# A change to a kernel

A Trainium2 kernel in raw Bass for eight cores. Each change is traced through the code before it is run; then its result is given, and at the end why.

## The kernel

This version passes the check below. Parts that the changes do not touch are left out, as marked.

~~~python
import numpy as np
import concourse.bass as bass
from concourse import mybir
from contextlib import ExitStack
F32 = mybir.dt.float32
F16 = mybir.dt.float16
I32 = mybir.dt.int32
I16 = mybir.dt.int16
U8 = mybir.dt.uint8
ALU = mybir.AluOpType
ACT = mybir.ActivationFunctionType
AX = mybir.AxisListType
P = 128
CORES, B, S, D = 8, 2, 1024, 2048
TOK = 512
COLS = 1024
NT = TOK // P
KT = D // P
NC = 512
CH = D // NC
KP = 4
PIECES = KT // KP
OT = COLS // P
UNITS = 2 * OT
UI = D // 2
HALVES = 2 * NT
ROWS = 4
BANKS = 4
FILL = 4
WORDS = D // 32
LEVELS = 16
LEAVES = LEVELS // 2
SELECTS = LEAVES - 1
LAST = UNITS - 1
HALVED = (LAST - 1, LAST)
BATCHES = OT // 2
EPS = 1e-5
MID = 128.0
BIT0_AFTER = (1, 5, 9)
CENTRES_AFTER = {(2, 1): ((1, 2), (1, 3)), (2, 2): ((2, 0), (2, 1)), (2, 4): ((2, 2),), (2, 5): ((2, 3),),
                 (3, 2): ((3, 0), (3, 1)), (3, 4): ((3, 3),)}
POOL_ROWS = (6, 7)
ACT_SCALES = (0, 2, 4)
PAIRS = ((0, 1), (2, 3))
POOL_CENTRES = [piece for pieces in CENTRES_AFTER.values() for piece in pieces]
Y_BANKS = 2
FILL_AFTER = {0: 4, 2: 5, 5: 6, 8: 7, 10: 8, 13: 9, 16: 10, 19: 11, 22: 12, 25: 13, 27: 14, 28: 15}
X1_AFTER = {0: (2, 3), 2: (4, 5), 5: (6, 7)}
X1_OUT_AFTER = {4: (0, 1), 5: (2, 3), 7: (4, 5), 8: (6, 7)}
EARLY = 12
Y_AFTER = {6: 0, 7: 1, 9: 2, 10: 3, 12: 4, 13: 5}
NSCALE = 1024.0
BITS = 0x01010101
LEAF_ORDER = ((0, 0), (1, 1), (3, 2), (2, 3), (5, 4), (7, 5), (6, 6), (4, 7))
def act_leaves(n):
    return (0, 3, 1) if n >= 6 else (0, 1) if n == 3 else (0,)
def pool_leaves(n):
    return [i for i, _ in LEAF_ORDER if i not in act_leaves(n)]
def act_made(n, i):
    return sum(len(act_leaves(m)) for m in range(n)) + act_leaves(n)[::-1].index(i) + 1
def pool_made(n, i):
    return sum(len(pool_leaves(m)) for m in range(n)) + pool_leaves(n).index(i) + 1
class Count:
    def __init__(self):
        self.n = 0
    def tick(self):
        self.n += 1
        return self.n
def build(nc, x, ctx, par6, qplanes, lut4, bias, out):
    es = ExitStack()
    with es:
        def sb(name, shape, dt):
            return es.enter_context(nc.sbuf_tensor(name, shape, dt))
        def pb(name, shape, dt):
            return es.enter_context(nc.psum_tensor(name, shape, dt))
        def sem(name):
            return es.enter_context(nc.semaphore(name))
# ... lines 78 to 80 left out
        xs = sb("xs", [P, NT, D], F32)
        x1T = xs[:, :, UI:].rearrange("p t (o m) -> p t o m", m=TOK)
        area = sb("area", [P, 64 * 256], I32)
        ctx_st = area[:, 0:32 * 256].bitcast(F32).rearrange("p (j k n) -> p j k n", j=PIECES, k=KP)
        q2 = area[:, 32 * 256:].bitcast(F16).rearrange("p (s k n) -> p s k n", s=2, k=KT)
        q2_int = area[:, 32 * 256:].bitcast(I16).rearrange("p (s k n) -> p s k n", s=2, k=KT)
        nT = area[:, 0:32 * 256].bitcast(F16).rearrange("p (k e m) -> p k e m", k=KT, e=2)
        wT_upper = area[:, 32 * 256:].bitcast(F16).rearrange("p (o k e m) -> p o k e m", o=OT // 2, k=KT, e=2)
        rowq = area[:, 48 * 256:].bitcast(F16).rearrange("p (s n) -> p s n", s=HALVES)
        rowq_int = area[:, 48 * 256:].bitcast(I16).rearrange("p (s n) -> p s n", s=HALVES)
        q1_area = sb("q1_area", [P, 16 * 256], I32)
        q1T = q1_area[:, :].bitcast(F16).rearrange("p (t k m) -> p t k m", t=NT, k=KT)
        rown = q1_area[:, :].bitcast(F32).rearrange("p (s n) -> p s n", s=ROWS)
# ... lines 94 to 100 left out
        par = sb("par", [P, 6], F32)
        S1, Z1, S2, Z2 = range(4)
        der = sb("der", [P, 12], F32)
        RS1, RS2, TX, TF, ALPHA, C1, C2, CC1, CC2, SS, TFN = range(11)
        flag = sb("flag", [P, 1], I32)
        byte_bits = sb("byte_bits", [P, 8], I32)
        ident = sb("ident", [P, P], F16)
        ident32 = sb("ident32", [P, P], F32)
        ones = sb("ones", [P, NC], F16)
        c1m = sb("c1m", [P, 2, P], F16)
        c1k = sb("c1k", [P, 2, P], F16)
        c2m = sb("c2m", [P, 2, NC], F16)
        st1 = sb("st1", [P, NT, 4, 6], F32)
        sums = sb("sums", [P, 2, NT, CH], F32)
        unread = sb("unread", [P, NC], F16)
# ... lines 116 to 119 left out
        lq = sb("lq", [P, 2, NT], F32)
# ... lines 121 to 126 left out
        acc = pb("acc", [P, 4, NC], F32)
        acc_half = acc[:, :, :].bitcast(F16)
        tp = pb("tp", [P, 2, NC], F32)
# ... lines 130 to 138 left out
        bits_set = sem("bits_set")
        ident_zero, ident_ready, ones_ready = sem("ident_zero"), sem("ident_ready"), sem("ones_ready")
        cm_hi, cm_ready = sem("cm_hi"), sem("cm_ready")
        flag_ready, tanh_ready, der_ready, lut_ready = sem("flag_ready"), sem("tanh_ready"), sem("der_ready"), sem("lut_ready")
        var_ready, root_ready, ln_ready = sem("var_ready"), sem("root_ready"), sem("ln_ready")
        row_scaled, row_clipped = [sem("row_scaled_act"), sem("row_scaled_pool")], sem("row_clipped")
        q1_full, q1_out = sem("q1_full"), sem("q1_out")
        w_full, w_out = sem("w_full"), sem("w_out")
        n_full, n_hi, n_lo = sem("n_full"), sem("n_hi"), sem("n_lo")
        x1_full, x1_out = sem("x1_full"), sem("x1_out")
        ctx_scaled = sem("ctx_scaled")
        q2_ready = [[sem(f"q2_ready_{by}{j}") for j in range(PIECES)] for by in ("dve", "pool")]
        a_done, x1_added, x1_squared = sem("a_done"), sem("x1_added"), sem("x1_squared")
        shift_ready = sem("shift_ready")
        n_scaled = [sem("n_scaled_act"), sem("n_scaled_pool")]
# ... lines 154 to 158 left out
        def parts(n):
            return (slice(0, UI // 2), slice(UI // 2, UI)) if n in HALVED else (slice(0, UI),)
        def select_parts(n):
            return parts(n) if n == LAST else (slice(0, UI),)
        def split(n, v):
            return n + v + 1 + sum(m < n for m in HALVED)
        def first_leaf(n):
            return leaf[:, 0] if n % 2 == 0 else leaf0[:, 0]
        def wT(o):
            return wT_lower[:, o] if o < OT // 2 else wT_upper[:, o - OT // 2]
        def n_part(t, u, v, e):
            tiles = nT[:, :, e, t * P:(t + 1) * P].rearrange("p (s u) m -> p u s m", u=2)
            return tiles[:, u, FILL * v:FILL * v + FILL]
        def b0_bytes(n):
            o, h = n // 2, n % 2
            v = b0[:, (o // 2) % 2, o % 2, 4 * h:4 * h + 4].rearrange("p s w -> p (s w)")
            return v.bitcast(U8)
        def q2_piece(area, c, j):
            return area[:, c % 2, j * KP:(j + 1) * KP].rearrange("p k n -> p (k n)")
        def q2_bytes(c, j):
            return q2_piece(q2_int, c, j)[:, KP * NC // 2:].bitcast(U8)
        def ctx_piece(j):
            return ctx_st[:, j].rearrange("p k n -> p (k n)")
        block = es.enter_context(nc.Block())
        @block.sync
        def _(sp):
            sp.dma_start(par[:, :], par6.partition_broadcast(P)).then_inc(par_in, 16)
            sp.dma_start(lut[:, :, :], lut4.rearrange("(t p) v -> p t v", p=P)).then_inc(lut_in, 16)
            def load_planes(g):
                sp.dma_start(qw[:, g % 2].rearrange("p t b w -> p t (b w)"), q_v[:, 2 * g:2 * g + 2]).then_inc(qw_in[g % 2], 16)
            def load_ctx(c, j):
                if c:
                    sp.wait_ge(ctx_scaled, PIECES * (c - 1) + j + 1)
                sp.dma_start(ctx_st[:, j], ctx_v[:, j * KP:(j + 1) * KP, c * NC:(c + 1) * NC]).then_inc(ctx_in[j], 16)
            load_planes(0)
            for t in range(NT):
                sp.dma_start(xs[:, t], x_v[t]).then_inc(x_in[t], 16)
            for j in range(PIECES):
                load_ctx(0, j)
            sp.dma_start(bia[:, :], bias.rearrange("(t p) -> p t", p=P), allow_slow_non_contiguous=True).then_inc(bias_in, 16)
            load_planes(1)
            for c in range(1, CH):
                for j in range(PIECES):
                    load_ctx(c, j)
            for g in range(2, BATCHES):
                sp.wait_ge(masks_made, 4 * (g - 1))
                sp.wait_ge(b0_ready, g - 1)
                load_planes(g)
            for o in range(OT):
                if o < len(Y_AFTER):
                    sp.wait_ge(y_ready, o + 1)
                else:
                    sp.wait_ge(y_last, o - len(Y_AFTER) + 1)
                sp.dma_start(out[o * P:(o + 1) * P, :], o_st[:, o % 2]).then_inc(out_done[o % 2], 16)
            for s in range(2):
                sp.wait_ge(out_done[s], 16 * (OT // 2))
        @block.gpsimd
        def _(pool):
            G = nc.gpsimd
            pool.memset(byte_bits[:, 0:1], BITS).then_inc(bits_set, 1)
            pool.memset(ones[:, :], 1.0).then_inc(ones_ready, 1)
            pool.memset(ident[:, :], 0.0).then_inc(ident_zero, 1)
            pool.memset(ident32[:, :], 0.0).then_inc(ident_zero, 1)
            pool.wait_ge(ident_zero, 2)
            for eye in (ident, ident32):
                pool.affine_select(out=eye[:, :], in_=eye[:, :], compare_op=ALU.not_equal, fill=1.0, base=0,
                                   pattern=[[-1, P]], channel_multiplier=1).then_inc(ident_ready, 1)
            def w_low(n, v=0):
                pool.wait_ge(w_hi, split(n, v))
                part = parts(n)[v]
                G.tensor_tensor(w_hl[:, n % 2, 1, part], first_leaf(n)[:, part], w_hl[:, n % 2, 0, part], ALU.subtract).then_inc(w_lo, 1)
            def leaf_made(n, i):
                freed = dict(LEAF_ORDER)[i]
                if n:
                    pool.wait_ge(selected, SELECTS * (n - 1) + freed)
                G.tensor_scalar(leaf[:, i], b0_bytes(n), lutd[:, n // 2, i:i + 1], lut[:, n // 2, 2 * i:2 * i + 1],
                                ALU.mult, ALU.add).then_inc(pool_leaf_made, 1)
            def leaves(n):
                pool.wait_ge(b0_ready, n // 4 + 1)
                for a, i in enumerate(pool_leaves(n)):
                    leaf_made(n, i)
                    for c, j in CENTRES_AFTER.get((n, a), ()):
                        ctx_centre(c, j)
            def ctx_centre(c, j):
                pool.wait_ge(ctx_scaled, PIECES * c + j + 1)
                G.tensor_scalar(q2_piece(q2, c, j), q2_bytes(c, j), 1.0, -MID, ALU.mult, ALU.add).then_inc(q2_ready[1][j], 1)
            def scale(n):
                t, h = n // 2, n % 2
                G.tensor_scalar(rowq_int[:, n], xs[:, t, h * UI:(h + 1) * UI], lq[:, 0, t:t + 1], lq[:, 1, t:t + 1],
                                ALU.mult, ALU.add).then_inc(row_scaled[1], 1)
            def n_rows(n):
                t, u = n // 2, n % 2
                pool.wait_ge(ln_ready, 3 + t // 2)
                pool.wait_ge(n_full, 2 * (n - ROWS) + 2)
                G.tensor_scalar(rown[:, n % ROWS], xs[:, t, u * UI:(u + 1) * UI], lnx[:, 0, t:t + 1], lnx[:, 1, t:t + 1],
                                ALU.mult, ALU.add).then_inc(n_scaled[1], 1)
            def out_add(o):
                pool.wait_ge(y_scaled, o + 1)
                pool.wait_ge(x1_out, o + 1)
                G.tensor_tensor(o_st[:, o % 2], o_st[:, o % 2], x1T[:, o // 2, o % 2], ALU.add).then_inc(y_ready, 1)
            def zero_points():
                pool.wait_ge(der_ready, 1)
                pool.wait_ge(ones_ready, 1)
                for m, c in ((c1m, C1), (c2m, C2)):
                    width = m.shape[2]
                    G.tensor_scalar(m[:, 0], ones[:, 0:width], der[:, c:c + 1], None, ALU.mult).then_inc(cm_hi, 1)
                pool.wait_ge(cm_hi, 2)
                for m, c in ((c1m, C1), (c2m, C2)):
                    G.tensor_scalar(m[:, 1], m[:, 0], -1.0, der[:, c:c + 1], ALU.mult, ALU.add).then_inc(cm_hi, 1)
                pool.wait_ge(cm_hi, 4)
                G.tensor_scalar(c1k[:, :, :], c1m[:, :, :], float(KT), None, ALU.mult).then_inc(cm_ready, 1)
            pool.wait_ge(lut_ready, 1)
            leaves(0)
            pool.wait_ge(ln_ready, 1)
            scale(1)
            scale(3)
            zero_points()
            pool.wait_ge(ln_ready, 2)
            scale(5)
            scale(6)
            scale(7)
            leaves(1)
            for n in range(2, UNITS):
                w_low(n - 2)
# ... lines 283 to 293 left out
        def _(act):
            A = nc.scalar
            def root(n, t):
                act.wait_ge(var_ready, n)
                A.activation(ln[:, 1, t], ln[:, 0, t], ACT.Sqrt).then_inc(root_ready, 1)
            def leaves(n):
                if n >= UNITS:
                    return
                act.wait_ge(b0_ready, n // 4 + 1)
                for i in act_leaves(n)[::-1]:
                    if i == 0 and n >= 2:
                        act.wait_ge(w_lo, n - 1)
                    if i:
                        act.wait_ge(selected, SELECTS * (n - 1) + dict(LEAF_ORDER)[i])
                    A.activation(first_leaf(n) if i == 0 else leaf[:, i], b0_bytes(n), ACT.Identity,
                                 bias=lut[:, n // 2, 2 * i:2 * i + 1], scale=lutd[:, n // 2, i:i + 1]).then_inc(act_leaf_made, 1)
            def scale(n):
                t, h = n // 2, n % 2
                A.activation(rowq_int[:, n], xs[:, t, h * UI:(h + 1) * UI], ACT.Identity, bias=lq[:, 1, t:t + 1],
                             scale=lq[:, 0, t:t + 1]).then_inc(row_scaled[0], 1)
            def q1_copy(n):
                t, h = n // 2, n % 2
                act.wait_ge(q1_full, n + 1)
                A.activation(q1T[:, t, 8 * h:8 * h + 8].rearrange("p k m -> p (k m)"), acc_half[:, n % BANKS], ACT.Copy,
                             bias=-MID).then_inc(q1_out, 1)
            def ctx_scale(c, j):
                act.wait_ge(ctx_in[j], 16 * (c + 1))
                if c == 1:
                    act.wait_ge(q1_full, HALVES)
                if c >= 2:
                    act.wait_ge(a_done, NT * (c - 1))
                quantized = q2_bytes(c, j) if (c, j) in POOL_CENTRES else q2_piece(q2_int, c, j)
                A.activation(quantized, ctx_piece(j), ACT.Relu, bias=par[:, Z2:Z2 + 1], scale=der[:, RS2:RS2 + 1]).then_inc(ctx_scaled, 1)
            def x1_square(c, tiles=range(NT)):
                act.wait_ge(shift_ready, 2)
                for t in tiles:
                    act.wait_ge(x1_added, NT * c + t + 1)
                    if c or t:
                        act.wait_ge(x1_squared, NT * c + t)
                    A.activation(unread[:, :], xs[:, t, c * NC:(c + 1) * NC], ACT.Square, bias=shift[:, 0, t:t + 1],
                                 accum_out=sums[:, 1, t, c:c + 1]).then_inc(x1_squared, 1)
            def w_copy(n, halves=range(2)):
                o, h = n // 2, n % 2
                for v in halves:
                    act.wait_ge(w_full, 2 * n + v + 1)
                    k = 8 * h + 4 * v
                    A.activation(wT(o)[:, k:k + 4].rearrange("p k e m -> p (k e m)"), tph[:, v], ACT.Copy).then_inc(w_out, 1)
            def w_high(n, v=0):
                act.wait_ge(selected, SELECTS * (n + 1 + (v if n == LAST else 0)))
                if n >= 2:
                    act.wait_ge(w_full, 2 * (n - 2) + 2)
                part = parts(n)[v]
                A.activation(w_hl[:, n % 2, 0, part], first_leaf(n)[:, part], ACT.Copy).then_inc(w_hi, 1)
# ... lines 347 to 359 left out
            def y_scale(o):
                act.wait_ge(f_done, o + 1)
                if o >= 2:
                    act.wait_ge(out_done[o % 2], 16 * (o // 2))
                A.activation(o_st[:, o % 2], acc[:, o % Y_BANKS], ACT.Copy, scale=ro[:, 0, o:o + 1]).then_inc(y_scaled, 1)
            def x1_copy(o):
                act.wait_ge(x1_full, o + 1)
                A.activation(x1T[:, o // 2, o % 2], acc[:, Y_BANKS + o % 2], ACT.Identity, bias=ro[:, 1, o:o + 1]).then_inc(x1_out, 1)
            def n_rows(n):
                t, u = n // 2, n % 2
                act.wait_ge(ln_ready, 3 + t // 2)
                if n < ROWS:
                    act.wait_ge(a_done, NT * (CH - 1) + n + 1)
                else:
                    act.wait_ge(n_full, 2 * (n - ROWS) + 2)
                A.activation(rown[:, n % ROWS], xs[:, t, u * UI:(u + 1) * UI], ACT.Identity, bias=lnx[:, 1, t:t + 1],
                             scale=lnx[:, 0, t:t + 1]).then_inc(n_scaled[0], 1)
            def n_high(n):
                t, u = n // 2, n % 2
                for v in range(2):
                    g = 2 * n + v
                    act.wait_ge(n_full, g + 1)
                    A.activation(n_part(t, u, v, 0), acc[:, g % BANKS].rearrange("p (s m) -> p s m", s=FILL), ACT.Copy).then_inc(n_hi, 1)
            act.wait_ge(par_in, 16)
            A.activation(der[:, TX:TX + 2], par[:, 4:6], ACT.Tanh).then_inc(tanh_ready, 1)
            act.wait_ge(lut_ready, 1)
            leaves(0)
            root(1, slice(0, 2))
            act.wait_ge(ln_ready, 1)
            scale(0)
            scale(2)
            q1_copy(0)
            q1_copy(1)
            root(2, slice(2, 4))
            ctx_scale(0, 0)
            act.wait_ge(ln_ready, 2)
            scale(4)
            for n in range(2, HALVES):
                q1_copy(n)
            ctx_scale(0, 1)
            leaves(1)
            ctx_scale(0, 2)
            ctx_scale(0, 3)
            w_high(0)
            for j in range(PIECES):
                ctx_scale(1, j)
# ... lines 406 to 418 left out
            w_high(2)
            x1_square(2)
            leaves(4)
            x1_square(CH - 1, PAIRS[0])
            root(3, slice(0, 2))
            n_rows(0)
            n_rows(1)
            w_copy(2)
            w_high(3)
            x1_square(CH - 1, PAIRS[1])
            n_high(0)
            root(4, slice(2, 4))
            n_rows(2)
            leaves(5)
            n_high(1)
            n_rows(3)
            for n in range(2, HALVES):
                n_high(n)
                if n + 2 < HALVES and n + 2 not in POOL_ROWS:
                    n_rows(n + 2)
            act.wait_ge(bias_in, 16)
            for n in range(4, LAST - 1):
                unit_step(n)
# ... lines 442 to 448 left out
        def _(dve):
            V = nc.vector
            own = Count()
            def after(v):
                dve.wait_ge(dve_done, v)
            def step(inst):
                inst.then_inc(dve_done, 1)
                return own.tick()
            def col(i):
                return der[:, i:i + 1]
            dve.wait_ge(bits_set, 1)
            for n in range(1, 8):
                step(V.tensor_scalar(byte_bits[:, n:n + 1], byte_bits[:, 0:1], n, None, ALU.logical_shift_left))
            dve.wait_ge(par_in, 16)
            step(V.reciprocal(col(RS1), par[:, S1:S1 + 1]))
            step(V.reciprocal(col(RS2), par[:, S2:S2 + 1]))
            step(V.tensor_scalar(col(C1), par[:, Z1:Z1 + 1], -1.0, MID, ALU.mult, ALU.add))
            step(V.tensor_scalar(col(C2), par[:, Z2:Z2 + 1], -1.0, MID, ALU.mult, ALU.add))
            a = step(V.tensor_tensor(col(SS), par[:, S1:S1 + 1], par[:, S2:S2 + 1], ALU.mult))
            after(a)
            step(V.tensor_tensor(col(CC1), col(C1), col(C1), ALU.mult))
            a = step(V.tensor_tensor(col(CC2), col(C2), col(C2), ALU.mult))
            after(a)
            a = step(V.tensor_tensor(col(CC1), col(CC1), col(CC2), ALU.add))
            after(a)
            V.tensor_scalar(flag[:, :], col(CC1), 0.0, None, ALU.is_gt).then_inc(flag_ready, 1)
            dve.wait_ge(tanh_ready, 1)
            V.tensor_tensor(col(ALPHA), col(SS), col(TX), ALU.mult).then_inc(der_ready, 1)
            a = step(V.tensor_scalar(col(TFN), col(TF), 1.0 / NSCALE, None, ALU.mult))
            dve.wait_ge(lut_in, 16)
            a = step(V.tensor_reduce(rmax[:, 0], lut[:, :, :], AX.X, ALU.max, apply_absolute_value=True))
            after(a)
# ... lines 481 to 494 left out
            def bit0(g):
                dve.wait_ge(qw_in[g % 2], 16 * (g // 2 + 1))
                if g >= 2:
                    n = 4 * (g - 1) - 1
                    dve.wait_ge(pool_leaf_made, pool_made(n, pool_leaves(n)[-1]))
                    dve.wait_ge(act_leaf_made, act_made(n, act_leaves(n)[-1]))
                for s in range(8):
                    i = V.tensor_scalar(b0[:, g % 2, :, s], qw[:, g % 2, :, 0], s, BITS, ALU.logical_shift_right, ALU.bitwise_and)
                    if s < 7:
                        step(i)
                    else:
                        i.then_inc(b0_ready, 1)
            def unit(n):
                o, h = n // 2, n % 2
                if n:
                    dve.wait_ge(selected, SELECTS * n)
                words = qw[:, (o // 2) % 2, o % 2:o % 2 + 1, 1:4].rearrange("p a b w -> p b a w").broadcast_to([P, 3, 4, WORDS])
                bits = byte_bits[:, 4 * h:4 * h + 4].rearrange("p (a s c) -> p a s c", a=1, c=1).broadcast_to([P, 3, 4, WORDS])
                V.tensor_tensor(mk_words[:, :, :, :], words, bits, ALU.bitwise_and).then_inc(masks_made, 1)
                dve.wait_ge(masks_made, n + 1)
                yield
                L = [first_leaf(n), *(leaf[:, i] for i in range(1, LEAVES))]
                for v, part in enumerate(select_parts(n)):
                    yield from tree(n, L, part, SELECTS * (n + v))
            def tree(n, L, part, before):
                def made(i):
                    if i in act_leaves(n):
                        dve.wait_ge(act_leaf_made, act_made(n, i))
                    else:
                        dve.wait_ge(pool_leaf_made, pool_made(n, i))
                def choose(dst, bit, src, fresh=(), results=0):
                    for i in fresh:
                        made(i)
                    if results:
                        dve.wait_ge(selected, before + results)
                    V.copy_predicated(L[dst][:, part], mk_bytes[:, bit - 1, part], L[src][:, part]).then_inc(selected, 1)
# ... lines 531 to 544 left out
            def some(steps):
                for _ in range(steps):
                    next(selects)
            def units():
                for n in range(UNITS):
                    yield from unit(n)
                    if n in BIT0_AFTER:
                        bit0(1 + BIT0_AFTER.index(n))
            def x_stats(t):
                dve.wait_ge(x_in[t], 16)
                for j in range(4):
                    a = step(V.bn_stats(st1[:, t, j], xs[:, t, j * NC:(j + 1) * NC]))
                after(a)
                step(V.bn_aggr(mv[:, 0, t], st1[:, t].rearrange("p a n -> p (a n)")))
            def normal(w, n, t, between=lambda: None):
                after(own.n)
                V.tensor_scalar(ln[:, 0, t], mv[:, w, t, 1], EPS, None, ALU.add).then_inc(var_ready, 1)
                between()
                dve.wait_ge(root_ready, n)
                after(step(V.reciprocal(ln[:, 2, t], ln[:, 1, t])))
                after(step(V.tensor_tensor(ln[:, 3, t], ln[:, 2, t], ln[:, 2, t], ALU.mult)))
                after(step(V.tensor_tensor(ln[:, 3, t], ln[:, 3, t], ln[:, 0, t], ALU.mult)))
                after(step(V.tensor_scalar(ln[:, 3, t], ln[:, 3, t], -0.5, 1.5, ALU.mult, ALU.add)))
                after(step(V.tensor_tensor(ln[:, 3, t], ln[:, 3, t], ln[:, 2, t], ALU.mult)))
            def normal_q1(n, t):
                after(own.n)
                V.tensor_scalar(shift[:, 0, t], mv[:, 0, t, 0], -1.0, None, ALU.mult).then_inc(shift_ready, 1)
                normal(0, n, t)
                after(step(V.tensor_scalar(lq[:, 0, t], ln[:, 3, t], col(RS1), None, ALU.mult)))
                after(step(V.tensor_tensor(ln[:, 2, t], mv[:, 0, t, 0], lq[:, 0, t], ALU.mult)))
                V.tensor_scalar(lq[:, 1, t], ln[:, 2, t], -1.0, par[:, Z1:Z1 + 1], ALU.mult, ALU.add).then_inc(ln_ready, 1)
            def q1_clip(n):
                by = n not in ACT_SCALES
                dve.wait_ge(row_scaled[by], sum((m not in ACT_SCALES) == by for m in range(n + 1)))
                V.tensor_scalar(rowq[:, n], rowq_int[:, n], 0.0, 255.0, ALU.max, ALU.min).then_inc(row_clipped, 1)
            def ctx_centre(c, j):
                dve.wait_ge(ctx_scaled, PIECES * c + j + 1)
                V.tensor_scalar(q2_piece(q2, c, j), q2_piece(q2_int, c, j), 255.0, -MID, ALU.min, ALU.add).then_inc(q2_ready[0][j], 1)
            def x1_add(c, t):
                dve.wait_ge(a_done, NT * c + t + 1)
                v = xs[:, t, c * NC:(c + 1) * NC]
                V.scalar_tensor_tensor(v, acc[:, t], col(ALPHA), v, ALU.mult, ALU.add,
                                       accum_out=sums[:, 0, t, c:c + 1]).then_inc(x1_added, 1)
            def x1_chunk(c):
                for t in range(NT):
                    x1_add(c, t)
            def normal_n(n, pair, between):
                t = slice(pair[0], pair[-1] + 1)
                some(1)
                dve.wait_ge(x1_added, NT * (CH - 1) + pair[-1] + 1)
                dve.wait_ge(x1_squared, NT * (CH - 1) + pair[-1] + 1)
                after(step(V.tensor_reduce(moments[:, :, t], sums[:, :, t, :], AX.X, ALU.add)))
                after(step(V.tensor_scalar(mv[:, 1, t, :].rearrange("p t m -> p m t"), moments[:, :, t], 1.0 / D, None, ALU.mult)))
# ... lines 598 to 602 left out
                after(step(V.tensor_tensor(ln[:, 2, t], mv[:, 1, t, 0], lnx[:, 0, t], ALU.mult)))
                V.tensor_scalar(lnx[:, 1, t], ln[:, 2, t], -1.0, None, ALU.mult).then_inc(ln_ready, 1)
            def n_low(t, u):
                for v in range(2):
                    g = 4 * t + 2 * u + v
                    dve.wait_ge(n_hi, g + 1)
                    V.tensor_tensor(n_part(t, u, v, 1), acc[:, g % BANKS].rearrange("p (s m) -> p s m", s=FILL),
                                    n_part(t, u, v, 0), ALU.subtract).then_inc(n_lo, 1)
            selects = units()
            bit0(0)
            x_stats(0)
            x_stats(1)
            normal_q1(1, slice(0, 2))
            x_stats(2)
            for n in range(4):
                q1_clip(n)
            x_stats(3)
            normal_q1(2, slice(2, 4))
            some(1)
            q1_clip(4)
            q1_clip(5)
            ctx_centre(0, 0)
            q1_clip(6)
            some(1)
            q1_clip(7)
            some(5)
            ctx_centre(0, 1)
            some(1)
            ctx_centre(0, 2)
            some(1)
            ctx_centre(0, 3)
            some(3)
            ctx_centre(1, 0)
            for t in range(NT):
                x1_add(0, t)
            ctx_centre(1, 1)
            some(2)
            dve.wait_ge(bias_in, 16)
            step(V.tensor_scalar(ro[:, 1], bia[:, :], col(TF), None, ALU.mult))
            some(1)
            some(4)
            x1_chunk(1)
            some(8)
            ctx_centre(3, 2)
            some(1)
            x1_chunk(2)
            some(4)
            for n, pair in enumerate(PAIRS):
                for t in pair:
                    x1_add(CH - 1, t)
# ... lines 653 to 657 left out
            for _ in selects:
                pass
            dve.wait_ge(w_hi, split(LAST, 1))
            part = parts(LAST)[1]
            V.tensor_tensor(w_hl[:, LAST % 2, 1, part], first_leaf(LAST)[:, part], w_hl[:, LAST % 2, 0, part], ALU.subtract).then_inc(w_lo_last, 1)
            for o in range(len(Y_AFTER), OT):
                dve.wait_ge(f_done, o + 1)
                dve.wait_ge(x1_out, o + 1)
                dve.wait_ge(out_done[o % 2], 16 * (o // 2))
                V.scalar_tensor_tensor(o_st[:, o % 2], acc[:, o % Y_BANKS], ro[:, 0, o:o + 1], x1T[:, o // 2, o % 2],
                                       ALU.mult, ALU.add).then_inc(y_last, 1)
        @block.tensor
        def _(pe):
            T = nc.tensor
            def q1_fill(n):
                pe.wait_ge(row_clipped, n + 1)
                if n >= BANKS:
                    pe.wait_ge(q1_out, n - BANKS + 1)
                for k in range(KT // 2):
                    last = T.transpose(acc_half[:, n % BANKS, k * P:(k + 1) * P], rowq[:, n, k * P:(k + 1) * P], ident[:, :])
                last.then_inc(q1_full, 1)
            def w_fill(n, halves=range(2)):
                for v in halves:
                    if n == LAST and v:
                        pe.wait_ge(w_lo_last, 1)
                    else:
                        pe.wait_ge(w_lo, split(n, v if n in HALVED else 0))
                    if n:
                        pe.wait_ge(w_out, 2 * (n - 1) + v + 1)
                    for k in range(4):
                        for e in range(2):
                            i = 2 * k + e
                            last = T.transpose(tph[:, v, i * P:(i + 1) * P],
                                               w_hl[:, n % 2, e, (4 * v + k) * P:(4 * v + k + 1) * P], ident[:, :])
                    last.then_inc(w_full, 1)
            def n_fill(t, u):
                n = 2 * t + u
                by = n in POOL_ROWS
                pe.wait_ge(n_scaled[by], sum((m in POOL_ROWS) == by for m in range(n + 1)))
                for v in range(2):
                    g = 2 * n + v
                    if g >= BANKS:
                        pe.wait_ge(n_lo, g - BANKS + 1)
                    for i in range(FILL):
                        rows = rown[:, n % ROWS].rearrange("p (t s) -> p s t", s=8)[:, FILL * v + i]
                        last = T.transpose(acc[:, g % BANKS, i * P:(i + 1) * P], rows, ident32[:, :])
                    last.then_inc(n_full, 1)
            def x1_fill(o):
                bank = Y_BANKS + o % 2
                if o < 2:
                    pe.wait_ge(n_lo, KT * NT // FILL - BANKS + bank + 1)
                else:
                    pe.wait_ge(x1_out, o - 1)
                for t in range(NT):
                    last = T.transpose(acc[:, bank, t * P:(t + 1) * P], xs[:, t, o * P:(o + 1) * P], ident32[:, :])
                last.then_inc(x1_full, 1)
            def off_middle(s, tiles):
                for t in tiles:
                    for e in range(2):
                        for k in range(KT):
                            T.matmul(acc[:, t], q1T[:, t, k], c2m[:, e], start=False, stop=False)
                            T.matmul(acc[:, t], c1m[:, e], q2[:, s, k], start=False, stop=False)
                        for e2 in range(2):
                            T.matmul(acc[:, t], c1k[:, e], c2m[:, e2], start=False, stop=False)
            def x1_chunk(c, tiles=range(NT), fills={}):
                for j in range(PIECES):
                    by = (c, j) in POOL_CENTRES
                    pe.wait_ge(q2_ready[by][j], sum(((m, j) in POOL_CENTRES) == by for m in range(c + 1)))
                    if j == PIECES - 1:
                        if c == 0:
                            pe.wait_ge(cm_ready, 1)
                        with pe.If(off_mid > 0):
                            off_middle(c % 2, tiles)
                        pe.end_ifs()
                    for t in tiles:
                        if j == 0 and c:
                            pe.wait_ge(x1_added, NT * (c - 1) + t + 1)
                        for k in range(j * KP, (j + 1) * KP):
                            last = T.matmul(acc[:, t], q1T[:, t, k], q2[:, c % 2, k], start=k == 0, stop=k == KT - 1)
                        if j == PIECES - 1:
                            last.then_inc(a_done, 1)
                    if j in fills:
                        w_fill(fills[j])
            def ffn(n):
                o, h = n // 2, n % 2
                dst = acc[:, o % Y_BANKS]
                if h == 0 and o >= Y_BANKS:
                    pe.wait_ge(y_scaled, o - Y_BANKS + 1)
                for v in range(2):
                    pe.wait_ge(w_out, 2 * n + v + 1)
                    for k in range(8 * h + 4 * v, 8 * h + 4 * v + 4):
                        w = wT(o)[:, k]
                        T.matmul(dst, w[:, 0], nT[:, k, 0], start=k == 0, stop=False)
                        T.matmul(dst, w[:, 0], nT[:, k, 1], start=False, stop=False)
                        last = T.matmul(dst, w[:, 1], nT[:, k, 0], start=False, stop=k == KT - 1)
                        if n == LAST and v == 0 and k == 8 * h + 1:
                            w_fill(LAST, (1,))
                    if h == 1 and v == 1:
                        last.then_inc(f_done, 1)
                    if 2 * n + v in FILL_AFTER:
                        m = FILL_AFTER[2 * n + v]
                        w_fill(m, (0,) if m == LAST else range(2))
# ... lines 760 to 783 left out
def declare_and_build(nc):
    def given(name, shape, dt=F32):
        return nc.dram_tensor(name, shape, dt, kind="ExternalInput").ap()
    x = given("x", (TOK, D))
    ctx = given("ctx", (D, D))
    par6 = given("par6", (6,))
    planes = given("planes", (COLS, 4, WORDS), I32)
    lut4 = given("lut4", (COLS, LEVELS))
    bias = given("bias", (COLS,))
    out = nc.dram_tensor("out", (COLS, TOK), F32, kind="ExternalOutput").ap()
    build(nc, x, ctx, par6, planes, lut4, bias, out)
# ... lines 795 to 801 left out
    lut4, bias = np.asarray(L0_ffn_lut4), np.asarray(L0_ffn_bias)
# ... lines 803 to 805 left out
    cores = []
    for b, t, h in places:
        def own_first(a, axis):
            return np.roll(a, -h * (a.shape[axis] // 2), axis)
# ... lines 810 to 824 left out
~~~

## The check

Each version is built for the chip and then run in the instruction-level simulator with its race detector on. The run must end, and the outputs must be finite and agree with the reference within bounds. A version can fail by a data race, a semaphore race, a deadlock, NaN or inf, wrong values, a read of memory that it has not written, or a refusal by the build. The simulator fills memory that was never written with NaN and refuses most reads of bytes that still belong to an earlier tile.

## Change 1, to the kernel above

~~~diff
--- before.py
+++ after.py
@@ -36,13 +36,12 @@
 BATCHES = OT // 2
 EPS = 1e-5
 MID = 128.0
+TOP = 1024.0
+TOP_WORD = float(np.array([0x64006400], np.int32).view(np.float32)[0])
+QUAD = 32
 BIT0_AFTER = (1, 5, 9)
-CENTRES_AFTER = {(2, 1): ((1, 2), (1, 3)), (2, 2): ((2, 0), (2, 1)), (2, 4): ((2, 2),), (2, 5): ((2, 3),),
-                 (3, 2): ((3, 0), (3, 1)), (3, 4): ((3, 3),)}
 POOL_ROWS = (6, 7)
-ACT_SCALES = (0, 2, 4)
 PAIRS = ((0, 1), (2, 3))
-POOL_CENTRES = [piece for pieces in CENTRES_AFTER.values() for piece in pieces]
 Y_BANKS = 2
 FILL_AFTER = {0: 4, 2: 5, 5: 6, 8: 7, 10: 8, 13: 9, 16: 10, 19: 11, 22: 12, 25: 13, 27: 14, 28: 15}
 X1_AFTER = {0: (2, 3), 2: (4, 5), 5: (6, 7)}
@@ -83,11 +82,11 @@
         area = sb("area", [P, 64 * 256], I32)
         ctx_st = area[:, 0:32 * 256].bitcast(F32).rearrange("p (j k n) -> p j k n", j=PIECES, k=KP)
         q2 = area[:, 32 * 256:].bitcast(F16).rearrange("p (s k n) -> p s k n", s=2, k=KT)
-        q2_int = area[:, 32 * 256:].bitcast(I16).rearrange("p (s k n) -> p s k n", s=2, k=KT)
+        q2_bytes = area[:, 32 * 256:].bitcast(U8).rearrange("p (s k n b) -> p s k n b", s=2, k=KT, b=2)
         nT = area[:, 0:32 * 256].bitcast(F16).rearrange("p (k e m) -> p k e m", k=KT, e=2)
         wT_upper = area[:, 32 * 256:].bitcast(F16).rearrange("p (o k e m) -> p o k e m", o=OT // 2, k=KT, e=2)
         rowq = area[:, 48 * 256:].bitcast(F16).rearrange("p (s n) -> p s n", s=HALVES)
-        rowq_int = area[:, 48 * 256:].bitcast(I16).rearrange("p (s n) -> p s n", s=HALVES)
+        rowq_bytes = area[:, 48 * 256:].bitcast(U8).rearrange("p (t n b) -> p t n b", t=NT, b=2)
         q1_area = sb("q1_area", [P, 16 * 256], I32)
         q1T = q1_area[:, :].bitcast(F16).rearrange("p (t k m) -> p t k m", t=NT, k=KT)
         rown = q1_area[:, :].bitcast(F32).rearrange("p (s n) -> p s n", s=ROWS)
@@ -101,15 +100,15 @@
         par = sb("par", [P, 6], F32)
         S1, Z1, S2, Z2 = range(4)
         der = sb("der", [P, 12], F32)
-        RS1, RS2, TX, TF, ALPHA, C1, C2, CC1, CC2, SS, TFN = range(11)
+        RS1, RS2, TX, TF, ALPHA, C1, KC1, CC1, CZ, SS, TFN = range(11)
         flag = sb("flag", [P, 1], I32)
         byte_bits = sb("byte_bits", [P, 8], I32)
         ident = sb("ident", [P, P], F16)
         ident32 = sb("ident32", [P, P], F32)
         ones = sb("ones", [P, NC], F16)
         c1m = sb("c1m", [P, 2, P], F16)
-        c1k = sb("c1k", [P, 2, P], F16)
-        c2m = sb("c2m", [P, 2, NC], F16)
+        cz = sb("cz", [P, NC], F16)
+        r_hl = sb("r_hl", [P, NC], F16)
         st1 = sb("st1", [P, NT, 4, 6], F32)
         sums = sb("sums", [P, 2, NT, CH], F32)
         unread = sb("unread", [P, NC], F16)
@@ -139,15 +138,17 @@
         bits_set = sem("bits_set")
         ident_zero, ident_ready, ones_ready = sem("ident_zero"), sem("ident_ready"), sem("ones_ready")
         cm_hi, cm_ready = sem("cm_hi"), sem("cm_ready")
+        tops_set = sem("tops_set")
+        r_full, r_hi, r_lo = sem("r_full"), sem("r_hi"), sem("r_lo")
+        cz_lo = sem("cz_lo")
         flag_ready, tanh_ready, der_ready, lut_ready = sem("flag_ready"), sem("tanh_ready"), sem("der_ready"), sem("lut_ready")
         var_ready, root_ready, ln_ready = sem("var_ready"), sem("root_ready"), sem("ln_ready")
-        row_scaled, row_clipped = [sem("row_scaled_act"), sem("row_scaled_pool")], sem("row_clipped")
+        row_scaled = sem("row_scaled")
         q1_full, q1_out = sem("q1_full"), sem("q1_out")
         w_full, w_out = sem("w_full"), sem("w_out")
         n_full, n_hi, n_lo = sem("n_full"), sem("n_hi"), sem("n_lo")
         x1_full, x1_out = sem("x1_full"), sem("x1_out")
         ctx_scaled = sem("ctx_scaled")
-        q2_ready = [[sem(f"q2_ready_{by}{j}") for j in range(PIECES)] for by in ("dve", "pool")]
         a_done, x1_added, x1_squared = sem("a_done"), sem("x1_added"), sem("x1_squared")
         shift_ready = sem("shift_ready")
         n_scaled = [sem("n_scaled_act"), sem("n_scaled_pool")]
@@ -173,10 +174,6 @@
             o, h = n // 2, n % 2
             v = b0[:, (o // 2) % 2, o % 2, 4 * h:4 * h + 4].rearrange("p s w -> p (s w)")
             return v.bitcast(U8)
-        def q2_piece(area, c, j):
-            return area[:, c % 2, j * KP:(j + 1) * KP].rearrange("p k n -> p (k n)")
-        def q2_bytes(c, j):
-            return q2_piece(q2_int, c, j)[:, KP * NC // 2:].bitcast(U8)
         def ctx_piece(j):
             return ctx_st[:, j].rearrange("p k n -> p (k n)")
         block = es.enter_context(nc.Block())
@@ -217,6 +214,8 @@
             G = nc.gpsimd
             pool.memset(byte_bits[:, 0:1], BITS).then_inc(bits_set, 1)
             pool.memset(ones[:, :], 1.0).then_inc(ones_ready, 1)
+            for s in (1, 0):
+                pool.memset(area[:, (32 + 16 * s) * 256:(48 + 16 * s) * 256].bitcast(F32), TOP_WORD).then_inc(tops_set, 1)
             pool.memset(ident[:, :], 0.0).then_inc(ident_zero, 1)
             pool.memset(ident32[:, :], 0.0).then_inc(ident_zero, 1)
             pool.wait_ge(ident_zero, 2)
@@ -235,17 +234,8 @@
                                 ALU.mult, ALU.add).then_inc(pool_leaf_made, 1)
             def leaves(n):
                 pool.wait_ge(b0_ready, n // 4 + 1)
-                for a, i in enumerate(pool_leaves(n)):
+                for i in pool_leaves(n):
                     leaf_made(n, i)
-                    for c, j in CENTRES_AFTER.get((n, a), ()):
-                        ctx_centre(c, j)
-            def ctx_centre(c, j):
-                pool.wait_ge(ctx_scaled, PIECES * c + j + 1)
-                G.tensor_scalar(q2_piece(q2, c, j), q2_bytes(c, j), 1.0, -MID, ALU.mult, ALU.add).then_inc(q2_ready[1][j], 1)
-            def scale(n):
-                t, h = n // 2, n % 2
-                G.tensor_scalar(rowq_int[:, n], xs[:, t, h * UI:(h + 1) * UI], lq[:, 0, t:t + 1], lq[:, 1, t:t + 1],
-                                ALU.mult, ALU.add).then_inc(row_scaled[1], 1)
             def n_rows(n):
                 t, u = n // 2, n % 2
                 pool.wait_ge(ln_ready, 3 + t // 2)
@@ -259,24 +249,13 @@
             def zero_points():
                 pool.wait_ge(der_ready, 1)
                 pool.wait_ge(ones_ready, 1)
-                for m, c in ((c1m, C1), (c2m, C2)):
-                    width = m.shape[2]
-                    G.tensor_scalar(m[:, 0], ones[:, 0:width], der[:, c:c + 1], None, ALU.mult).then_inc(cm_hi, 1)
+                G.tensor_scalar(c1m[:, 0], ones[:, 0:P], der[:, C1:C1 + 1], 0.0, ALU.mult, ALU.add).then_inc(cm_hi, 1)
+                G.tensor_scalar(cz[:, :], ones[:, :], der[:, CZ:CZ + 1], 0.0, ALU.mult, ALU.add).then_inc(cm_hi, 1)
                 pool.wait_ge(cm_hi, 2)
-                for m, c in ((c1m, C1), (c2m, C2)):
-                    G.tensor_scalar(m[:, 1], m[:, 0], -1.0, der[:, c:c + 1], ALU.mult, ALU.add).then_inc(cm_hi, 1)
-                pool.wait_ge(cm_hi, 4)
-                G.tensor_scalar(c1k[:, :, :], c1m[:, :, :], float(KT), None, ALU.mult).then_inc(cm_ready, 1)
+                G.tensor_scalar(c1m[:, 1], c1m[:, 0], -1.0, der[:, C1:C1 + 1], ALU.mult, ALU.add).then_inc(cm_ready, 1)
             pool.wait_ge(lut_ready, 1)
             leaves(0)
-            pool.wait_ge(ln_ready, 1)
-            scale(1)
-            scale(3)
             zero_points()
-            pool.wait_ge(ln_ready, 2)
-            scale(5)
-            scale(6)
-            scale(7)
             leaves(1)
             for n in range(2, UNITS):
                 w_low(n - 2)
@@ -307,23 +286,28 @@
                         act.wait_ge(selected, SELECTS * (n - 1) + dict(LEAF_ORDER)[i])
                     A.activation(first_leaf(n) if i == 0 else leaf[:, i], b0_bytes(n), ACT.Identity,
                                  bias=lut[:, n // 2, 2 * i:2 * i + 1], scale=lutd[:, n // 2, i:i + 1]).then_inc(act_leaf_made, 1)
-            def scale(n):
-                t, h = n // 2, n % 2
-                A.activation(rowq_int[:, n], xs[:, t, h * UI:(h + 1) * UI], ACT.Identity, bias=lq[:, 1, t:t + 1],
-                             scale=lq[:, 0, t:t + 1]).then_inc(row_scaled[0], 1)
+            def scale(t):
+                act.wait_ge(tops_set, 1)
+                act.wait_ge(ln_ready, t // 2 + 1)
+                A.activation(rowq_bytes[:, t, :, 0], xs[:, t], ACT.Relu, bias=lq[:, 1, t:t + 1],
+                             scale=lq[:, 0, t:t + 1]).then_inc(row_scaled, 1)
             def q1_copy(n):
                 t, h = n // 2, n % 2
                 act.wait_ge(q1_full, n + 1)
                 A.activation(q1T[:, t, 8 * h:8 * h + 8].rearrange("p k m -> p (k m)"), acc_half[:, n % BANKS], ACT.Copy,
-                             bias=-MID).then_inc(q1_out, 1)
+                             bias=-(MID + TOP)).then_inc(q1_out, 1)
+            def r_high():
+                act.wait_ge(r_full, 1)
+                A.activation(r_hl[:, :], tp[:, 0], ACT.Identity, bias=der[:, KC1:KC1 + 1]).then_inc(r_hi, 1)
             def ctx_scale(c, j):
                 act.wait_ge(ctx_in[j], 16 * (c + 1))
                 if c == 1:
                     act.wait_ge(q1_full, HALVES)
                 if c >= 2:
                     act.wait_ge(a_done, NT * (c - 1))
-                quantized = q2_bytes(c, j) if (c, j) in POOL_CENTRES else q2_piece(q2_int, c, j)
-                A.activation(quantized, ctx_piece(j), ACT.Relu, bias=par[:, Z2:Z2 + 1], scale=der[:, RS2:RS2 + 1]).then_inc(ctx_scaled, 1)
+                act.wait_ge(tops_set, 2)
+                A.activation(q2_bytes[:, c % 2, j * KP:(j + 1) * KP, :, 0], ctx_st[:, j], ACT.Relu, bias=par[:, Z2:Z2 + 1],
+                             scale=der[:, RS2:RS2 + 1]).then_inc(ctx_scaled, 1)
             def x1_square(c, tiles=range(NT)):
                 act.wait_ge(shift_ready, 2)
                 for t in tiles:
@@ -385,20 +369,20 @@
             act.wait_ge(lut_ready, 1)
             leaves(0)
             root(1, slice(0, 2))
-            act.wait_ge(ln_ready, 1)
             scale(0)
-            scale(2)
+            scale(1)
             q1_copy(0)
             q1_copy(1)
             root(2, slice(2, 4))
             ctx_scale(0, 0)
-            act.wait_ge(ln_ready, 2)
-            scale(4)
+            scale(2)
+            scale(3)
             for n in range(2, HALVES):
                 q1_copy(n)
             ctx_scale(0, 1)
             leaves(1)
             ctx_scale(0, 2)
+            r_high()
             ctx_scale(0, 3)
             w_high(0)
             for j in range(PIECES):
@@ -419,17 +403,17 @@
             w_high(2)
             x1_square(2)
             leaves(4)
+            w_high(3)
             x1_square(CH - 1, PAIRS[0])
             root(3, slice(0, 2))
             n_rows(0)
             n_rows(1)
+            leaves(5)
             w_copy(2)
-            w_high(3)
             x1_square(CH - 1, PAIRS[1])
             n_high(0)
             root(4, slice(2, 4))
             n_rows(2)
-            leaves(5)
             n_high(1)
             n_rows(3)
             for n in range(2, HALVES):
@@ -463,13 +447,11 @@
             step(V.reciprocal(col(RS1), par[:, S1:S1 + 1]))
             step(V.reciprocal(col(RS2), par[:, S2:S2 + 1]))
             step(V.tensor_scalar(col(C1), par[:, Z1:Z1 + 1], -1.0, MID, ALU.mult, ALU.add))
-            step(V.tensor_scalar(col(C2), par[:, Z2:Z2 + 1], -1.0, MID, ALU.mult, ALU.add))
+            step(V.tensor_scalar(col(CZ), par[:, Z2:Z2 + 1], TOP, -1.0 / QUAD, ALU.add, ALU.mult))
             a = step(V.tensor_tensor(col(SS), par[:, S1:S1 + 1], par[:, S2:S2 + 1], ALU.mult))
             after(a)
-            step(V.tensor_tensor(col(CC1), col(C1), col(C1), ALU.mult))
-            a = step(V.tensor_tensor(col(CC2), col(C2), col(C2), ALU.mult))
-            after(a)
-            a = step(V.tensor_tensor(col(CC1), col(CC1), col(CC2), ALU.add))
+            step(V.tensor_scalar(col(KC1), col(C1), float(D), None, ALU.mult))
+            a = step(V.tensor_tensor(col(CC1), col(C1), col(C1), ALU.mult))
             after(a)
             V.tensor_scalar(flag[:, :], col(CC1), 0.0, None, ALU.is_gt).then_inc(flag_ready, 1)
             dve.wait_ge(tanh_ready, 1)
@@ -573,13 +555,14 @@
                 after(step(V.tensor_scalar(lq[:, 0, t], ln[:, 3, t], col(RS1), None, ALU.mult)))
                 after(step(V.tensor_tensor(ln[:, 2, t], mv[:, 0, t, 0], lq[:, 0, t], ALU.mult)))
                 V.tensor_scalar(lq[:, 1, t], ln[:, 2, t], -1.0, par[:, Z1:Z1 + 1], ALU.mult, ALU.add).then_inc(ln_ready, 1)
-            def q1_clip(n):
-                by = n not in ACT_SCALES
-                dve.wait_ge(row_scaled[by], sum((m not in ACT_SCALES) == by for m in range(n + 1)))
-                V.tensor_scalar(rowq[:, n], rowq_int[:, n], 0.0, 255.0, ALU.max, ALU.min).then_inc(row_clipped, 1)
-            def ctx_centre(c, j):
-                dve.wait_ge(ctx_scaled, PIECES * c + j + 1)
-                V.tensor_scalar(q2_piece(q2, c, j), q2_piece(q2_int, c, j), 255.0, -MID, ALU.min, ALU.add).then_inc(q2_ready[0][j], 1)
+            def r_low():
+                dve.wait_ge(cm_hi, 2)
+                for q in (QUAD, 3 * QUAD):
+                    rows = slice(q, q + QUAD)
+                    V.tensor_scalar(cz[rows, :], cz[rows, :], -1.0, der[rows, CZ:CZ + 1], ALU.mult, ALU.add).then_inc(cz_lo, 1)
+                dve.wait_ge(r_hi, 1)
+                low = slice(2 * QUAD, P)
+                V.scalar_tensor_tensor(r_hl[low, :], tp[low, 0], der[low, KC1:KC1 + 1], r_hl[low, :], ALU.add, ALU.subtract).then_inc(r_lo, 1)
             def x1_add(c, t):
                 dve.wait_ge(a_done, NT * c + t + 1)
                 v = xs[:, t, c * NC:(c + 1) * NC]
@@ -614,39 +597,19 @@
             x_stats(1)
             normal_q1(1, slice(0, 2))
             x_stats(2)
-            for n in range(4):
-                q1_clip(n)
             x_stats(3)
             normal_q1(2, slice(2, 4))
-            some(1)
-            q1_clip(4)
-            q1_clip(5)
-            ctx_centre(0, 0)
-            q1_clip(6)
-            some(1)
-            q1_clip(7)
-            some(5)
-            ctx_centre(0, 1)
-            some(1)
-            ctx_centre(0, 2)
-            some(1)
-            ctx_centre(0, 3)
-            some(3)
-            ctx_centre(1, 0)
-            for t in range(NT):
-                x1_add(0, t)
-            ctx_centre(1, 1)
-            some(2)
+            some(11)
+            r_low()
+            some(4)
+            x1_chunk(0)
             dve.wait_ge(bias_in, 16)
             step(V.tensor_scalar(ro[:, 1], bia[:, :], col(TF), None, ALU.mult))
-            some(1)
-            some(4)
+            some(8)
             x1_chunk(1)
-            some(8)
-            ctx_centre(3, 2)
-            some(1)
+            some(9)
             x1_chunk(2)
-            some(4)
+            some(5)
             for n, pair in enumerate(PAIRS):
                 for t in pair:
                     x1_add(CH - 1, t)
@@ -670,7 +633,7 @@
         def _(pe):
             T = nc.tensor
             def q1_fill(n):
-                pe.wait_ge(row_clipped, n + 1)
+                pe.wait_ge(row_scaled, n // 2 + 1)
                 if n >= BANKS:
                     pe.wait_ge(q1_out, n - BANKS + 1)
                 for k in range(KT // 2):
@@ -711,31 +674,37 @@
                 for t in range(NT):
                     last = T.transpose(acc[:, bank, t * P:(t + 1) * P], xs[:, t, o * P:(o + 1) * P], ident32[:, :])
                 last.then_inc(x1_full, 1)
+            def row_sums():
+                for k in range(KT):
+                    last = T.matmul(tp[:, 0], ones[:, 0:P], q1T[:, :, k], start=k == 0, stop=k == KT - 1)
+                last.then_inc(r_full, 1)
             def off_middle(s, tiles):
                 for t in tiles:
                     for e in range(2):
                         for k in range(KT):
-                            T.matmul(acc[:, t], q1T[:, t, k], c2m[:, e], start=False, stop=False)
                             T.matmul(acc[:, t], c1m[:, e], q2[:, s, k], start=False, stop=False)
-                        for e2 in range(2):
-                            T.matmul(acc[:, t], c1k[:, e], c2m[:, e2], start=False, stop=False)
             def x1_chunk(c, tiles=range(NT), fills={}):
                 for j in range(PIECES):
-                    by = (c, j) in POOL_CENTRES
-                    pe.wait_ge(q2_ready[by][j], sum(((m, j) in POOL_CENTRES) == by for m in range(c + 1)))
+                    pe.wait_ge(ctx_scaled, PIECES * c + j + 1)
                     if j == PIECES - 1:
                         if c == 0:
                             pe.wait_ge(cm_ready, 1)
+                            pe.wait_ge(cz_lo, 2)
+                            pe.wait_ge(r_lo, 1)
                         with pe.If(off_mid > 0):
                             off_middle(c % 2, tiles)
                         pe.end_ifs()
                     for t in tiles:
                         if j == 0 and c:
                             pe.wait_ge(x1_added, NT * (c - 1) + t + 1)
+                        if j == PIECES - 1:
+                            T.matmul(acc[:, t], r_hl[:, t * P:(t + 1) * P], cz[:, :], start=False, stop=False)
                         for k in range(j * KP, (j + 1) * KP):
                             last = T.matmul(acc[:, t], q1T[:, t, k], q2[:, c % 2, k], start=k == 0, stop=k == KT - 1)
                         if j == PIECES - 1:
                             last.then_inc(a_done, 1)
+                    if c == 0 and j == 1:
+                        row_sums()
                     if j in fills:
                         w_fill(fills[j])
             def ffn(n):
~~~

### Trace

1. Hunks, in order.
- Constants: TOP, TOP_WORD and QUAD come; the centring tables go.
- Views: `q2_bytes` and `rowq_bytes` are byte views of `area`.
- `der` slots: C2 and CC2 become KC1 and CZ. `c1k`/`c2m` become `cz`/`r_hl`.
- Semaphores tops_set, r_full, r_hi, r_lo and cz_lo are added; row_scaled becomes one; row_clipped and q2_ready go.
- Pool: two memsets of `area`; no scaling or centring; shorter `zero_points`.
- ACT: `scale(t)`, `q1_copy` bias, `r_high`, byte `ctx_scale`; `w_high(3)` and `leaves(5)` move earlier.
- DVE: CZ, KC1, `r_low`, new `some` counts.
- PE: waits on row_scaled and ctx_scaled, `row_sums` into `tp[:, 0]`, one correction matmul per tile, shorter `off_middle`.

2. Bytes and views. 0x6400 in fp16 is 1024, with a step of 1 up to 2048, so low byte q gives exactly 1024+q. The q2 area is 32*256*4 = 32768 B = 2*16*512*2. The row view is 16384 B = 4*2048*2. Index 0 of `b` is the low byte. The memset with s=1 covers words 48*256 to 64*256 (rowq and q2 slot 1); s=0 covers words 32*256 to 48*256. `scale` waits tops_set 1 and `ctx_scale` waits 2, so both the order and the regions match. The float word 0x64006400 is an ordinary normal number.

3. Can a value above 255 wrap now that the min is gone? The passing kernel already wrote Relu results to U8 for POOL_CENTRES pieces, and the Pool then only added -128 with no min. The u8 conversion therefore already carried that clip, and Relu covers the lower side.

4. Reuse. Rowq shares slot 1. `ctx_scale(1, j)` waits q1_full 8, after every rowq transpose. For c=2, slot 0 waits a_done 4; for c=3, slot 1 waits a_done 8. Only low bytes are rewritten, so each 0x64 survives.

5. Algebra. With a=q1-128 and b=1024+q2, the target (a+C1)(b-(1024+Z2)) sums to Σab + C1Σb - (1024+Z2)(Σa + 2048*C1). KC1 = C1*D with D=2048, and CZ = -(Z2+1024)/32. `off_middle` adds c1 hi and lo times q2, guarded by C1²>0. The last product is made by `r_hl` x `cz`: partitions 0-31 hi*hi, 32-63 hi*lo, 64-95 lo*hi, 96-127 lo*lo, each 32 times with CZ/32. `r_low` rewrites `cz` at rows 32-63 and 96-127, and `r_hl` at 64-127. The four terms are exactly present.

6. Does r overflow fp16? Raw Σa could reach 262144, but Σa stays fp32 in PSUM and r_hi converts Σa+KC1 = Σ(q1-Z1), a sum of layer-normalised values, near zero. The 1024 offset raises partial sums, with rounding of a few units at most beside dot products of tens of thousands. Values stay sound.

7. `row_sums` shapes: stationary `ones[:, 0:P]` is 128x128; moving `q1T[:, :, k]` is [128, 4, 128] = 512 columns; output is one bank. Token t*128+m matches `r_hl[:, t*P:(t+1)*P]`. start is at k=0 and stop at k=15. The correction uses start=False at j=3, after k=0 started the bank at j=0, before the final stop. First-flag clearing covers only the written bank (the Trainium skill, PSUM), so tp's group leaves acc's groups alone.

8. Who orders `ones` before `row_sums`? PE waits ctx_scaled 2, ACT waited tops_set 2, and the Pool issued the ones memset earlier. The GPSIMD page of the Trainium skill says an instruction completes when all eight cores are done, and the TensorE page calls GPSIMD per-Q7 strict FIFO. Hence completion of the later memset implies the earlier one. The chain closes for readers on another engine; the stale-read warning concerns Pool readers, and `zero_points` keeps its ones_ready wait.

9. tp bank 0 readers. `r_high` (ACT) waits r_full; `r_low` (DVE) waits r_hi before reading, so the two do not collide. The next writer is `w_fill(0)`, which needs w_lo 1, from `w_high(0)`, after `r_high` on ACT. Against DVE, PE passes `pe.wait_ge(r_lo, 1)` at j=3 of chunk 0. A fill after that is safe; the call site is left out, but a fill inside chunk 0 before j=3 would be an odd place, since `w_high(0)` follows `ctx_scale(0,3)`.

10. Operands. The DVE tensor_scalar starts at partitions 32 and 96 with 32 rows; the scalar_tensor_tensor starts at 64 with one PSUM tensor and one SBUF tensor. Scalars share those start partitions. All legal. KC1 reads C1 after `after(a)`; ACT reads KC1 after ln_ready, well past it. `cz_lo` 2 and `cm_ready` 1 both reach PE before use. SBUF falls: 2560 B out, 2048 B in.

11. Cycle in chunk 0? DVE `some(11)` needs leaves of units 0 and 1. Pool `leaves(1)` follows `zero_points`, which needs only der_ready and ones_ready. ACT `leaves(1)` follows q1 copies and `ctx_scale(0,1)`. PE j=0 and j=1 need ctx_scaled 1 and 2, then `row_sums`; ACT `r_high` follows `ctx_scale(0,2)`; DVE `r_low` follows; PE j=3 proceeds. `root(2)` sits after q1_copy(1), needing row_scaled 1 only. No cycle.

12. Later select counts, if a unit takes 8 steps (tree is partly left out). Totals before chunks 0 to 3 were 12, 19, 28, 32 and become 15, 23, 32, 37. At 37, unit 4 has its masks and four selects. ACT `leaves(4)` follows `x1_square(2)`, which needs `x1_chunk(2)`, issued before `some(5)`. `w_high(3)` needs selected 28, reached at 32 steps, and w_full 4, which w_copy(1) before w_copy(2) already required. `leaves(5)` needs w_lo 4, from `w_low(3)` behind it; Pool `leaves(4)` needs selected up to 28. Satisfied.

13. Could `between` in the first `normal_n` reach unit 5 before ACT's `leaves(5)`, which sits behind `n_rows(0)` waiting ln_ready 3? After `some(1)` the count is 38; unit 5's first select is step 42. More than three steps there would close a cycle. The `between` argument is left out, so this cannot be settled; moving `leaves(5)` forward fits the larger counts.

14. Removed waits. q2_ready and row_clipped have no remaining printed user. PE's q1T readiness before chunk 0 never came from q2_ready 0; its wait lies in the left-out schedule.

15. Weighing: no printed line gives a wrong value, race or illegal operand. The riskiest new access is tp bank 0 shared by `row_sums`, `r_high`, `r_low` and `w_fill(0)`, closed by `dve.wait_ge(r_hi, 1)` and `pe.wait_ge(r_lo, 1)`. The remaining doubt is the unseen `between` count, a possible deadlock. The forecast is a pass.

Verdict before the run: it passes the check (chance of passing: 77 in 100).

### Result

The version passed the check. It also gave the right result on a Trainium2 chip.

## Why change 1 passed

A near version failed with a data race:

~~~text
RaceCondition: Serialization hazard (Pool instruction with Q7 core 2 reading SBUF partitions 32-47 then Pool instruction with Q7 core 0 reading SBUF partitions 32-47): the earlier instruction is Pool instruction #23 and engine Pool is only synchronized with Pool instructions through #22 when the current instruction issues; two Q7 cores both reading, or both writing, the same 16 SBUF partitions at the same time can corrupt data and hang the Pool engine (seen on trn2 hardware). Make the Pool engine wait for the earlier instruction's completion before it issues the current one.
Earlier instruction:
[cut]
~~~

From that version to this one:

~~~diff
--- before.py
+++ after.py
@@ -141,4 +141,5 @@
         tops_set = sem("tops_set")
         r_full, r_hi, r_lo = sem("r_full"), sem("r_hi"), sem("r_lo")
+        cz_lo = sem("cz_lo")
         flag_ready, tanh_ready, der_ready, lut_ready = sem("flag_ready"), sem("tanh_ready"), sem("der_ready"), sem("lut_ready")
         var_ready, root_ready, ln_ready = sem("var_ready"), sem("root_ready"), sem("ln_ready")
@@ -253,7 +254,4 @@
                 pool.wait_ge(cm_hi, 2)
                 G.tensor_scalar(c1m[:, 1], c1m[:, 0], -1.0, der[:, C1:C1 + 1], ALU.mult, ALU.add).then_inc(cm_ready, 1)
-                for q in (QUAD, 3 * QUAD):
-                    rows = slice(q, q + QUAD)
-                    G.tensor_scalar(cz[rows, :], cz[rows, :], -1.0, der[rows, CZ:CZ + 1], ALU.mult, ALU.add).then_inc(cm_ready, 1)
             pool.wait_ge(lut_ready, 1)
             leaves(0)
@@ -406,15 +404,15 @@
             x1_square(2)
             leaves(4)
+            w_high(3)
             x1_square(CH - 1, PAIRS[0])
             root(3, slice(0, 2))
             n_rows(0)
             n_rows(1)
+            leaves(5)
             w_copy(2)
-            w_high(3)
             x1_square(CH - 1, PAIRS[1])
             n_high(0)
             root(4, slice(2, 4))
             n_rows(2)
-            leaves(5)
             n_high(1)
             n_rows(3)
@@ -559,4 +557,8 @@
                 V.tensor_scalar(lq[:, 1, t], ln[:, 2, t], -1.0, par[:, Z1:Z1 + 1], ALU.mult, ALU.add).then_inc(ln_ready, 1)
             def r_low():
+                dve.wait_ge(cm_hi, 2)
+                for q in (QUAD, 3 * QUAD):
+                    rows = slice(q, q + QUAD)
+                    V.tensor_scalar(cz[rows, :], cz[rows, :], -1.0, der[rows, CZ:CZ + 1], ALU.mult, ALU.add).then_inc(cz_lo, 1)
                 dve.wait_ge(r_hi, 1)
                 low = slice(2 * QUAD, P)
@@ -687,5 +689,6 @@
                     if j == PIECES - 1:
                         if c == 0:
-                            pe.wait_ge(cm_ready, 3)
+                            pe.wait_ge(cm_ready, 1)
+                            pe.wait_ge(cz_lo, 2)
                             pe.wait_ge(r_lo, 1)
                         with pe.If(off_mid > 0):
~~~

The place where this change could most easily have broken is the low half of `cz`. Only rows 32-63 and 96-127 may be rewritten, so the instruction starts at partition 32 or 96.

In the near version `zero_points` did this on Pool, directly after the full-height `c1m[:, 1]` instruction, with no wait between them. By the message's rule, two Q7 cores must not both read, or both write, the same 16 partitions at once. Pool cores are counted from the operand's start partition. The start-0 instruction therefore has core 2 on 32-47, and the start-32 one has core 0 there. Pool instruction #23 is therefore the `c1m[:, 1]` one: it is the only start-0 compute instruction between `pool.wait_ge(cm_hi, 2)` and the first slice, and that wait covers the compute instructions before it, which fits "through #22".

This version issues both slices on DVE in `r_low`, after `dve.wait_ge(cm_hi, 2)`, so every Pool operand printed in `zero_points` starts at partition 0. DVE has no such core map. `pe.wait_ge(cz_lo, 2)` holds the first reader of `cz`. The data order was already sound in the near version, where PE waited `cm_ready` 3; the fault was the overlap of cores. The diff also moves `w_high(3)` and `leaves(5)` on ACT, which adds no wait between those Pool instructions and plays no part in the reported fault. The chip run was right too.

The trace in hindsight. The forecast was right. Step 10 came nearest: it found the slices at 32 and 96 on DVE and `cz_lo` 2 before use. No step asked why they are not on Pool, so the real risk was closed only in part; step 15 ranked `tp` bank 0 riskiest.

Step 11 is false in "needs only der_ready and ones_ready": `zero_points` also has `pool.wait_ge(cm_hi, 2)`, met by Pool's own two instructions, so no cycle follows. Step 5 is false in "each 32 times with CZ/32": its own CZ = -(Z2+1024)/32 already holds the division, so each product is summed 32 times with CZ itself, and its conclusion stands.

Steps 9, 12, 13 and 14 rest on left-out lines, and step 6's size of the dot products is a guess. The pass settles, for this build, step 13's doubt about a deadlock and step 9's about an early fill.

To carry over. When a Pool compute instruction is added on a partition slice, compare its start partition with that of the Pool instructions still unfinished before it: where both read, or both write, the same 16 partitions, different starts put different Q7 cores on them unless a Pool wait on completion or an explicit drain stands between.
